# A change to a kernel

A Trainium2 kernel in Tile for eight cores. Each change is traced through the code before it is run; then its result is given, and at the end why.

## The inputs

From the reference program:

~~~python
kernel_name = 'mk_conv_seq_d2_conv_nchw192_r2_2932e1'
~~~

The reference program's inputs, by name, type and shape, before any split over the cores:

~~~text
x: bfloat16 [8, 96, 64, 64]
L0_conv_router_w: bfloat16 [4, 96]
L0_conv_router_b: bfloat16 [4]
L0_conv_fc1_w: bfloat16 [4, 192, 96]
L0_conv_fc1_b: bfloat16 [4, 192]
L0_conv_fc2_w: bfloat16 [4, 96, 192]
L0_conv_fc2_b: bfloat16 [4, 96]
L0_conv_scale: bfloat16 [1]
L1_conv_gamma: bfloat16 [96]
L1_conv_beta: bfloat16 [96]
L1_conv_W_in: bfloat16 [96, 384]
L1_conv_conv_w: bfloat16 [192, 4]
L1_conv_conv_b: bfloat16 [192]
L1_conv_W_xproj: bfloat16 [192, 38]
L1_conv_W_dt: bfloat16 [6, 192]
L1_conv_b_dt: bfloat16 [192]
L1_conv_A_log: bfloat16 [192, 16]
L1_conv_D: bfloat16 [192]
L1_conv_W_out: bfloat16 [192, 96]
~~~

## The kernel

This version passes the check below. Lines that stand in the diff are not repeated here, as marked.

~~~python
import concourse.bass as bass
import concourse.tile as tile
from concourse import mybir
from concourse.kernels.custom_comms.mesh import tile_mesh_allgather_device
BF = mybir.dt.bfloat16
F32 = mybir.dt.float32
ALU = mybir.AluOpType
AF = mybir.ActivationFunctionType
AX = mybir.AxisListType
L = 4096
C = 96
E = 4
HID = 192
DI = 192
NS = 16
T = 1024
NCH = L // T
def input_shard_spec():
    return {"x": (("core_a", "core_b", "hbm"), None, None, None)}
def kernel(tc, ins, outs):
    nc = tc.nc
    PS = bass.MemoryType.PSUM
    DR = bass.MemoryType.DRAM
    out = outs[0]
# ... lines 25 to 39 stand in the diff
        idb = cst.tile([128, 128], BF, name="idb")
        nc.vector.tensor_copy(idb[:], idf[:])
        xv = ins["x"][0].rearrange("c h w -> c (h w)")
# ... lines 43 to 50 stand in the diff
            for (k, r0, r1, e, h0) in ((3 * p, 0, 128, 2 * p, 0), (3 * p + 1, 0, 64, 2 * p, 128), (3 * p + 1, 64, 128, 2 * p + 1, 128), (3 * p + 2, 0, 128, 2 * p + 1, 0)):
                n = r1 - r0
                nc.scalar.dma_start(w1n[r0:r1, k, :], w1[e, h0:h0 + n, :])
                nc.scalar.dma_start(w2n[:, k, r0:r1], w2[e, :, h0:h0 + n])
                nc.gpsimd.dma_start(b1n[r0:r1, k:k + 1], b1v[e, h0:h0 + n, :])
        w1T = cst.tile([96, 6, 128], BF, name="w1T")
        w2T = cst.tile([128, 8, C], BF, name="w2T")
        nc.vector.memset(w2T[:], 0.0)
        for k in range(6):
            q = pst()
            mm(q[0:96, 0:128], w1n[:, k, :], idb[:])
            nc.scalar.copy(w1T[:, k, :], q[0:96, 0:128])
        for e in range(4):
            kf = 3 * (e // 2) + (0 if e % 2 == 0 else 2)
            kh = 3 * (e // 2) + 1
            q = pst()
            mm(q[:, 0:96], w2n[:, kf, :], idb[0:96, 0:96])
            nc.vector.tensor_copy(w2T[:, 2 * e, :], q[:, 0:96])
            q = pst()
            mm(q[:, 0:96], w2n[:, kh, :], idb[0:96, 0:96])
            s = slice(0, 64) if e % 2 == 0 else slice(64, 128)
            nc.vector.tensor_copy(w2T[s, 2 * e + 1, :], q[s, 0:96])
        b1f = cst.tile([128, 6], F32, name="b1f")
        nc.vector.tensor_copy(b1f[:], b1n[:])
        rwn = cst.tile([4, C], BF, name="rwn")
        nc.gpsimd.dma_start(rwn[:], ins["L0_conv_router_w"][:, :])
        rwT = cst.tile([96, 4], BF, name="rwT")
        q = pst()
        mm(q[0:96, 0:4], rwn[:], idb[0:4, 0:4])
        nc.vector.tensor_copy(rwT[:], q[0:96, 0:4])
        rbb = cst.tile([128, 4], BF, name="rbb")
        nc.gpsimd.dma_start(rbb[:], ins["L0_conv_router_b"][:].partition_broadcast(128))
        scb = cst.tile([128, 1], BF, name="scb")
        nc.gpsimd.dma_start(scb[:], ins["L0_conv_scale"][:].partition_broadcast(128))
        scf = cst.tile([128, 1], F32, name="scf")
        nc.vector.tensor_copy(scf[:], scb[:])
        b2r = cst.tile([1, 4 * C], BF, name="b2r")
        nc.gpsimd.dma_start(b2r[:], ins["L0_conv_fc2_b"][:, :].rearrange("e c -> (e c)").unsqueeze(0))
        ones = cst.tile([1, 128], BF, name="ones")
# ... lines 90 to 106 stand in the diff
                nc.gpsimd.dma_start(t[p0:p1, :], src[s0:s0 + p1 - p0].unsqueeze(1))
            f = cst.tile([128, 1], F32, name=name)
            nc.vector.tensor_copy(f[:], t[:])
            return f
        FR = ((0, 128, 0),)
        MR = ((0, 64, 128), (64, 128, 128))
        cbF = col("cbF", ins["L1_conv_conv_b"], FR)
        cbM = col("cbM", ins["L1_conv_conv_b"], MR)
        bdF = col("bdF", ins["L1_conv_b_dt"], FR)
        bdM = col("bdM", ins["L1_conv_b_dt"], MR)
        dF = col("dF", ins["L1_conv_D"], FR)
        dM = col("dM", ins["L1_conv_D"], MR)
        gmb = cst.tile([96, 2], BF, name="gmb")
        nc.gpsimd.dma_start(gmb[:, 0:1], ins["L1_conv_gamma"][:].unsqueeze(1))
        nc.gpsimd.dma_start(gmb[:, 1:2], ins["L1_conv_beta"][:].unsqueeze(1))
        gmf = cst.tile([96, 2], F32, name="gmf")
        nc.vector.tensor_copy(gmf[:], gmb[:])
        dgF = cst.tile([128, 128], BF, name="dgF")
        dgM = cst.tile([128, 128], BF, name="dgM")
        nc.vector.tensor_scalar(dgF[:], idf[:], dF[:], None, ALU.mult)
        nc.vector.tensor_scalar(dgM[:], idf[:], dM[:], None, ALU.mult)
        wx = ins["L1_conv_W_xproj"]
        wxF = cst.tile([128, 38], BF, name="wxF")
        nc.gpsimd.dma_start(wxF[:], wx[0:128, :])
        wxMf = cst.tile([128, 38], BF, name="wxMf")
        wxMr = cst.tile([128, 38], BF, name="wxMr")
        nc.vector.memset(wxMf[:], 0.0)
        nc.vector.memset(wxMr[:], 0.0)
        nc.gpsimd.dma_start(wxMf[0:64, :], wx[128:192, :])
        nc.gpsimd.dma_start(wxMr[64:128, :], wx[128:192, :])
        wdt = ins["L1_conv_W_dt"]
        wdF = cst.tile([6, 128], BF, name="wdF")
        nc.gpsimd.dma_start(wdF[:], wdt[:, 0:128])
        wdMf = cst.tile([6, 128], BF, name="wdMf")
        wdMr = cst.tile([6, 128], BF, name="wdMr")
        nc.vector.memset(wdMf[:], 0.0)
        nc.vector.memset(wdMr[:], 0.0)
        nc.gpsimd.dma_start(wdMf[:, 0:64], wdt[:, 128:192])
        nc.gpsimd.dma_start(wdMr[:, 64:128], wdt[:, 128:192])
        def negA(name, rows):
            t = cst.tile([128, NS], BF, name=name + "_b")
            for (p0, p1, s0) in rows:
                nc.gpsimd.dma_start(t[p0:p1, :], ins["L1_conv_A_log"][s0:s0 + p1 - p0, :])
            f = cst.tile([128, NS], F32, name=name)
            nc.scalar.activation(f[:], t[:], AF.Exp)
            nc.vector.tensor_scalar(f[:], f[:], -1.0, None, ALU.mult)
            return f
        AF_ = negA("AF", FR)
        AM_ = negA("AM", MR)
        dgA = {}
        for X, A_ in (("F", AF_), ("M", AM_)):
            t = cst.tile([128, NS, 128], BF, name="dgA" + X)
            for n in range(NS):
                nc.vector.tensor_scalar(t[:, n, :], idf[:], A_[:, n:n + 1], None, ALU.mult)
            dgA[X] = t
        dgA["R"] = dgA["F"]
        wo = ins["L1_conv_W_out"]
        woF = cst.tile([128, C], BF, name="woF")
        woM = cst.tile([64, C], BF, name="woM")
        nc.gpsimd.dma_start(woF[:], wo[0:128, :])
        nc.gpsimd.dma_start(woM[:], wo[128:192, :])
        nc.vector.tensor_scalar(woF[:], woF[:], 0.5, None, ALU.mult)
        nc.vector.tensor_scalar(woM[:], woM[:], 0.5, None, ALU.mult)
# ... lines 170 to 176 stand in the diff
        zd1 = dr.tile([64, L], BF, name="zd1")
        scr = {d: dr.tile([NCH, NS, T], BF, name="scr" + d) for d in "fr"}
# ... lines 179 to 269 stand in the diff
        def rv(i0, p, k):
# ... lines 271 to 457 stand in the diff
~~~

## The check

Each version is built for the chip and then run in the instruction-level simulator with its race detector on. The run must end, and the outputs must be finite and agree with the reference within bounds. A version can fail by a data race, a semaphore race, a deadlock, NaN or inf, wrong values, a read of memory that it has not written, or a refusal by the build. The simulator fills memory that was never written with NaN and refuses most reads of bytes that still belong to an earlier tile. Tile gives a tile its slot at its first write; tiles of one tag take their slots in the order in which the code first writes them, while other ready work may be reordered; a deadlock over slots is found when the kernel is built.

## Change 1, to the kernel above

~~~diff
--- before.py
+++ after.py
@@ -25,15 +25,17 @@
     from contextlib import ExitStack
     with ExitStack() as es:
         cst = es.enter_context(tc.tile_pool(name="cst", bufs=1))
-        wk = es.enter_context(tc.tile_pool(name="wk", bufs=2))
+        wk = es.enter_context(tc.tile_pool(name="wk", bufs=1))
         sc = es.enter_context(tc.tile_pool(name="sc", bufs=2))
         psm = es.enter_context(tc.tile_pool(name="psm", bufs=2, space=PS))
         psy = es.enter_context(tc.tile_pool(name="psy", bufs=1, space=PS))
         dr = es.enter_context(tc.tile_pool(name="dr", bufs=1, space=DR))
         def mm(o, l, r, start=True, stop=True):
             nc.tensor.matmul(o, lhsT=l, rhs=r, start=start, stop=stop)
-        def pst(shape=(128, 512)):
-            return psm.tile(list(shape), F32, name="mm", tag="mm")
+        def pst():
+            return psm.tile([128, 1024], F32, name="pt", tag="pt")
+        def lnexp():
+            nc.scalar.preload_act_table_set("natural_log_exp_and_others")
         idf = cst.tile([128, 128], F32, name="idf")
         nc.vector.memset(idf[:], 1.0)
         nc.gpsimd.affine_select(idf[:], idf[:], pattern=[[-1, 128]], compare_op=ALU.is_equal, fill=0.0, base=0, channel_multiplier=1)
@@ -43,8 +45,9 @@
         w1 = ins["L0_conv_fc1_w"]
         w2 = ins["L0_conv_fc2_w"]
         b1 = ins["L0_conv_fc1_b"]
-        w1n = cst.tile([128, 6, C], BF, name="w1n")
-        w2n = cst.tile([96, 6, 128], BF, name="w2n")
+        tmp = sc.tile([128, 4096], BF, name="ct", tag="ct", bufs=2)
+        w1n = tmp[:, 0:576].rearrange("p (k c) -> p k c", c=C)
+        w2n = tmp[0:96, 576:1344].rearrange("p (k c) -> p k c", c=128)
         b1n = cst.tile([128, 6], BF, name="b1n")
         b1v = b1[:, :].unsqueeze(2)
         for p in range(2):
@@ -90,17 +93,13 @@
         nc.vector.memset(ones[:], 1.0)
         win = cst.tile([96, 384], BF, name="win")
         nc.sync.dma_start(win[:], ins["L1_conv_W_in"][:, :])
-        cwb = cst.tile([96, 192, 4], BF, name="cwb")
-        nc.gpsimd.dma_start(cwb[:], ins["L1_conv_conv_w"][:, :].rearrange("e k -> (e k)").partition_broadcast(96))
+        cwb = tmp[0:96, 1344:2112].rearrange("p (e k) -> p e k", k=4)
+        nc.gpsimd.dma_start(tmp[0:96, 1344:2112], ins["L1_conv_conv_w"][:, :].rearrange("e k -> (e k)").partition_broadcast(96))
         wtF = cst.tile([96, 4, 128], BF, name="wtF")
-        wtMf = cst.tile([96, 4, 128], BF, name="wtMf")
-        wtMr = cst.tile([96, 4, 128], BF, name="wtMr")
-        nc.vector.memset(wtMf[:], 0.0)
-        nc.vector.memset(wtMr[:], 0.0)
+        wtM = cst.tile([96, 4, 64], BF, name="wtM")
         for k in range(4):
             nc.vector.tensor_tensor(wtF[:, k, :], win[:, 0:128], cwb[:, 0:128, k], ALU.mult)
-            nc.vector.tensor_tensor(wtMf[:, k, 0:64], win[:, 128:192], cwb[:, 128:192, k], ALU.mult)
-            nc.vector.tensor_tensor(wtMr[:, k, 64:128], win[:, 128:192], cwb[:, 128:192, k], ALU.mult)
+            nc.vector.tensor_tensor(wtM[:, k, :], win[:, 128:192], cwb[:, 128:192, k], ALU.mult)
         def col(name, src, bc_rows):
             t = cst.tile([128, 1], BF, name=name + "_b")
             for (p0, p1, s0) in bc_rows:
@@ -170,7 +169,8 @@
         xn = cst.tile([96, L + 6], BF, name="xn")
         nc.vector.memset(xn[:, 0:3], 0.0)
         nc.vector.memset(xn[:, L + 3:L + 6], 0.0)
-        yst = {X: cst.tile([128, L], BF, name="y" + X) for X in "FMR"}
+        yA = cst.tile([128, L], BF, name="yA")
+        yM = cst.tile([128, L], BF, name="yM")
         st = {X: cst.tile([128, NS], BF, name="st" + X) for X in "FMR"}
         x1d = dr.tile([128, L // 128, C], F32, name="x1d")
         zd0 = dr.tile([128, L], BF, name="zd0")
@@ -179,91 +179,117 @@
         dgd = {d: dr.tile([128, NS, 2, 4, 128], BF, name="dgd" + d) for d in "fr"}
         alls = dr.tile([8, 96, L], BF, name="alls")
         mined = dr.tile([96, L], BF, name="mined")
-        zt = sc.tile([128, 4, 2, 4, 128], BF, name="dg", tag="dg", bufs=3)
+        zt = sc.tile([128, 2, 2, 4, 128], BF, name="dg", tag="dg", bufs=6)
         nc.vector.memset(zt[:], 0.0)
         for d in "fr":
-            for g in range(4):
-                nc.sync.dma_start(dgd[d][:, 4 * g:4 * g + 4], zt[:])
-        def moe(c):
-            xs = wk.tile([96, T], BF, name="xs")
-            nc.sync.dma_start(xs[:], xv[:, c * T:(c + 1) * T])
-            x1T = wk.tile([128, 8, C], F32, name="x1T", bufs=1)
-            lg = pst()
-            lgv = lg[:, 0:32].rearrange("p (j e) -> p j e", e=4)
-            for j in range(8):
-                mm(lgv[:, j, :], xs[:, j * 128:j * 128 + 128], rwT[:])
-            l = wk.tile([128, 8, 4], F32, name="l")
-            nc.vector.tensor_tensor(l[:], lgv, rbb[:].unsqueeze(1).broadcast_to([128, 8, 4]), ALU.add)
-            m = wk.tile([128, 6, 8], F32, name="m")
-            tt = nc.vector.tensor_tensor
-            tt(m[:, 0], l[:, :, 0], l[:, :, 1], ALU.max)
-            tt(m[:, 1], l[:, :, 0], l[:, :, 1], ALU.min)
-            tt(m[:, 2], l[:, :, 2], l[:, :, 3], ALU.max)
-            tt(m[:, 3], l[:, :, 2], l[:, :, 3], ALU.min)
-            tt(m[:, 4], m[:, 0], m[:, 2], ALU.max)
-            tt(m[:, 5], m[:, 0], m[:, 2], ALU.min)
-            tt(m[:, 1], m[:, 1], m[:, 3], ALU.max)
-            tt(m[:, 5], m[:, 5], m[:, 1], ALU.max)
-            g = wk.tile([128, 8, 4], F32, name="g")
-            d = wk.tile([128, 8, 4], F32, name="d")
-            tt(m[:, 4], m[:, 4], m[:, 5], ALU.add)
-            nc.vector.scalar_tensor_tensor(d[:], m[:, 4].unsqueeze(2).broadcast_to([128, 8, 4]), -0.5, l[:], ALU.mult, ALU.add)
-            nc.scalar.activation(d[:], d[:], AF.Tanh)
-            nc.vector.tensor_scalar(d[:], d[:], 0.5, 0.5, ALU.mult, ALU.add)
-            tt(g[:], l[:], m[:, 5].unsqueeze(2).broadcast_to([128, 8, 4]), ALU.is_ge)
-            tt(g[:], g[:], d[:], ALU.mult)
-            nc.vector.tensor_scalar(g[:], g[:], scf[:], None, ALU.mult)
-            st6 = wk.tile([128, 8, 6], F32, name="st6")
-            mv = wk.tile([128, 8, 2], F32, name="mv")
-            for hf in range(2):
-                hid = wk.tile([128, 6, 512], BF, name="hid", bufs=1)
+            for g in range(8):
+                nc.sync.dma_start(dgd[d][:, 2 * g:2 * g + 2], zt[:])
+        tt = nc.vector.tensor_tensor
+        def moe_pieces(c):
+            S = {}
+            def p0():
+                xs = wk.tile([96, T], BF, name="xs")
+                nc.sync.dma_start(xs[:], xv[:, c * T:(c + 1) * T])
+                S["xs"] = xs
+                lg = pst()
+                lgv = lg[:, 0:32].rearrange("p (j e) -> p j e", e=4)
+                for j in range(8):
+                    mm(lgv[:, j, :], xs[:, j * 128:j * 128 + 128], rwT[:])
+                l = wk.tile([128, 8, 4], F32, name="l")
+                tt(l[:], lgv, rbb[:].unsqueeze(1).broadcast_to([128, 8, 4]), ALU.add)
+                m = wk.tile([128, 6, 8], F32, name="m")
+                tt(m[:, 0], l[:, :, 0], l[:, :, 1], ALU.max)
+                tt(m[:, 1], l[:, :, 0], l[:, :, 1], ALU.min)
+                tt(m[:, 2], l[:, :, 2], l[:, :, 3], ALU.max)
+                tt(m[:, 3], l[:, :, 2], l[:, :, 3], ALU.min)
+                tt(m[:, 4], m[:, 0], m[:, 2], ALU.max)
+                tt(m[:, 5], m[:, 0], m[:, 2], ALU.min)
+                tt(m[:, 1], m[:, 1], m[:, 3], ALU.max)
+                tt(m[:, 5], m[:, 5], m[:, 1], ALU.max)
+                g = wk.tile([128, 8, 4], F32, name="g")
+                d = wk.tile([128, 8, 4], F32, name="d")
+                tt(m[:, 4], m[:, 4], m[:, 5], ALU.add)
+                nc.vector.scalar_tensor_tensor(d[:], m[:, 4].unsqueeze(2).broadcast_to([128, 8, 4]), -0.5, l[:], ALU.mult, ALU.add)
+                tt(g[:], l[:], m[:, 5].unsqueeze(2).broadcast_to([128, 8, 4]), ALU.is_ge)
+                nc.vector.tensor_scalar(g[:], g[:], scf[:], 0.5, ALU.mult, ALU.mult)
+                hid = wk.tile([128, 6, T], BF, name="hid", tag="hid")
+                S["hid"], S["g"] = hid, g
                 for k in range(6):
                     q = pst()
-                    mm(q[:], w1T[:, k, :], xs[:, hf * 512:hf * 512 + 512])
+                    for hf in range(2):
+                        mm(q[:, hf * 512:hf * 512 + 512], w1T[:, k, :], xs[:, hf * 512:hf * 512 + 512])
                     nc.scalar.activation(hid[:, k, :], q[:], AF.Gelu, bias=b1f[:, k:k + 1])
-                for jh in range(4):
-                    j = hf * 4 + jh
+                nc.scalar.activation(d[:], d[:], AF.Tanh)
+                lnexp()
+                nc.vector.scalar_tensor_tensor(g[:], d[:], 1.0, g[:], ALU.add, ALU.mult)
+            def p1():
+                xs, hid, g = S["xs"], S["hid"], S["g"]
+                x1T = wk.tile([128, 8, C], F32, name="x1T")
+                mv = wk.tile([128, 8, 2], F32, name="mv")
+                st6 = wk.tile([128, 8, 6], F32, name="st6")
+                S["x1T"], S["mv"] = x1T, mv
+                for hf in range(2):
+                    ygs = []
+                    for jp in range(2):
+                        q = pst()
+                        for jh in range(2):
+                            j = hf * 4 + jp * 2 + jh
+                            b = jh * 512
+                            js = slice(j * 128, j * 128 + 128)
+                            mm(q[:, b:b + 384], ones[:], b2r[:], True, False)
+                            for e in range(4):
+                                kf = 3 * (e // 2) + (0 if e % 2 == 0 else 2)
+                                kh = 3 * (e // 2) + 1
+                                o = q[:, b + e * 96:b + e * 96 + 96]
+                                mm(o, hid[:, kf, js], w2T[:, 2 * e, :], False, False)
+                                mm(o, hid[:, kh, js], w2T[:, 2 * e + 1, :], False, e == 3)
+                        for jh in range(2):
+                            j = hf * 4 + jp * 2 + jh
+                            b = jh * 512
+                            yg = wk.tile([128, 4, C], BF, name="yg", bufs=4)
+                            tt(yg[:], q[:, b:b + 384].rearrange("p (e c) -> p e c", c=C), g[:, j, :].unsqueeze(2).broadcast_to([128, 4, C]), ALU.mult)
+                            ygs.append(yg)
                     q = pst()
-                    mm(q[:, 384:480], xs[:, j * 128:j * 128 + 128], idb[0:96, 0:96])
-                    mm(q[:, 0:384], ones[:], b2r[:], True, False)
-                    for e in range(4):
-                        kf = 3 * (e // 2) + (0 if e % 2 == 0 else 2)
-                        kh = 3 * (e // 2) + 1
-                        o = q[:, e * 96:e * 96 + 96]
-                        mm(o, hid[:, kf, jh * 128:jh * 128 + 128], w2T[:, 2 * e, :], False, False)
-                        mm(o, hid[:, kh, jh * 128:jh * 128 + 128], w2T[:, 2 * e + 1, :], False, e == 3)
-                    acc = x1T[:, j, :]
-                    nc.vector.tensor_copy(acc, q[:, 384:480])
-                    for e in range(4):
-                        nc.vector.scalar_tensor_tensor(acc, q[:, e * 96:e * 96 + 96], g[:, j, e:e + 1], acc, ALU.mult, ALU.add)
-                    nc.vector.bn_stats(st6[:, j, :], acc)
-                    nc.vector.bn_aggr(mv[:, j, :], st6[:, j, :])
-            nc.sync.dma_start(x1d[:, c * 8:c * 8 + 8, :], x1T[:])
-            rs = wk.tile([128, 8, 2], F32, name="rs")
-            nc.vector.tensor_scalar(rs[:, :, 0], mv[:, :, 1], 1e-5, None, ALU.add)
-            nc.scalar.activation(rs[:, :, 0], rs[:, :, 0], AF.Sqrt)
-            nc.vector.reciprocal(rs[:, :, 0], rs[:, :, 0])
-            nc.vector.scalar_tensor_tensor(rs[:, :, 1], mv[:, :, 0], -1.0, rs[:, :, 0], ALU.mult, ALU.mult)
-            for jj in range(2):
+                    for jj in range(4):
+                        j = hf * 4 + jj
+                        o = q[:, jj * 96:jj * 96 + 96]
+                        mm(o, xs[:, j * 128:j * 128 + 128], idb[0:96, 0:96], True, False)
+                        for e in range(4):
+                            mm(o, idb[:], ygs[jj][:, e, :], False, e == 3)
+                    nc.scalar.copy(x1T[:, hf * 4:hf * 4 + 4, :].rearrange("p j c -> p (j c)"), q[:, 0:384])
+                    for jj in range(4):
+                        j = hf * 4 + jj
+                        nc.vector.bn_stats(st6[:, j, :], q[:, jj * 96:jj * 96 + 96])
+                        nc.vector.bn_aggr(mv[:, j, :], st6[:, j, :])
+                nc.sync.dma_start(x1d[:, c * 8:c * 8 + 8, :], x1T[:])
+            def p2():
+                x1T, mv = S["x1T"], S["mv"]
+                rs = wk.tile([128, 8, 2], F32, name="rs")
+                nc.vector.tensor_scalar(rs[:, :, 0], mv[:, :, 1], 1e-5, None, ALU.add)
+                nc.scalar.activation(rs[:, :, 0], rs[:, :, 0], AF.Ln)
+                nc.scalar.activation(rs[:, :, 0], rs[:, :, 0], AF.Exp, scale=-0.5)
+                nc.vector.scalar_tensor_tensor(rs[:, :, 1], mv[:, :, 0], -1.0, rs[:, :, 0], ALU.mult, ALU.mult)
                 q = pst()
-                for j in range(4 * jj, 4 * jj + 4):
+                for j in range(8):
                     xh = wk.tile([128, C], BF, name="xh", bufs=4)
                     nc.vector.tensor_scalar(xh[:], x1T[:, j, :], rs[:, j, 0:1], rs[:, j, 1:2], ALU.mult, ALU.add)
-                    mm(q[0:96, (j % 4) * 128:(j % 4) * 128 + 128], xh[:], idb[:])
-                nc.vector.tensor_scalar(xn[:, 3 + c * T + jj * 512:3 + c * T + jj * 512 + 512], q[0:96, :], gmf[:, 0:1], gmf[:, 1:2], ALU.mult, ALU.add)
+                    mm(q[0:96, j * 128:j * 128 + 128], xh[:], idb[:])
+                nc.vector.tensor_scalar(xn[:, 3 + c * T:3 + c * T + T], q[0:96, :], gmf[:, 0:1], gmf[:, 1:2], ALU.mult, ALU.add)
+            return [p0, p1, p2]
         def zproj(c):
+            s0 = c * T
+            q = pst()
             for hf in range(2):
-                s0 = c * T + hf * 512
-                q = pst()
-                mm(q[:], win[:, 192:320], xn[:, 3 + s0:3 + s0 + 512])
-                z = wk.tile([128, 512], BF, name="z0")
-                nc.scalar.activation(z[:], q[:], AF.Silu)
-                nc.sync.dma_start(zd0[:, s0:s0 + 512], z[:])
-                q = pst()
-                mm(q[0:64, :], win[:, 320:384], xn[:, 3 + s0:3 + s0 + 512])
-                z = wk.tile([64, 512], BF, name="z1")
-                nc.scalar.activation(z[:], q[0:64, :], AF.Silu)
-                nc.sync.dma_start(zd1[:, s0:s0 + 512], z[:])
+                mm(q[:, hf * 512:hf * 512 + 512], win[:, 192:320], xn[:, 3 + s0 + hf * 512:3 + s0 + hf * 512 + 512])
+            z = wk.tile([128, T], BF, name="zo0")
+            nc.scalar.activation(z[:], q[:], AF.Silu)
+            nc.sync.dma_start(zd0[:, s0:s0 + T], z[:])
+            q = pst()
+            for hf in range(2):
+                mm(q[0:64, hf * 512:hf * 512 + 512], win[:, 320:384], xn[:, 3 + s0 + hf * 512:3 + s0 + hf * 512 + 512])
+            z = wk.tile([64, T], BF, name="zo1")
+            nc.scalar.activation(z[:], q[0:64, :], AF.Silu)
+            nc.sync.dma_start(zd1[:, s0:s0 + T], z[:])
         def fw(i0, p, k):
             s = i0 + p + k
             return xn[:, s:s + 1023:2]
@@ -271,187 +297,321 @@
             s = 3 + (L - 1 - i0 - p) + 3 - k
             e = s - 1023
             return xn[:, s:(e if e >= 0 else None):-2]
-        def prep(i):
-            R = {}
+        PB = {"F": 1, "M": 1, "R": 2}
+        def prep_pieces(i, R, zch=()):
             i0 = i * T
-            for X in "FRM":
-                R["xr" + X] = wk.tile([128, 2, 512], BF, name="xr" + X, bufs=1)
-                R["dts" + X] = wk.tile([128, 512], F32, name="dts" + X, bufs=1)
-                R["dte" + X] = wk.tile([128, 512], BF, name="dte" + X, bufs=1)
-                R["dto" + X] = wk.tile([128, 512], BF, name="dto" + X, bufs=1)
-                R["uT" + X] = wk.tile([128, 2, 4, 128], BF, name="uT" + X, bufs=1)
-            for X in "FRM":
-                for p in range(2):
+            db = {}
+            def p0():
+                for X in "FRM":
+                    R["xr" + X] = wk.tile([128, 2, 512], BF, name="xr" + X, bufs=PB[X])
                     q = pst()
-                    for k in range(4):
-                        if X == "M":
-                            mm(q[:], wtMf[:, k, :], fw(i0, p, k), k == 0, False)
-                            mm(q[:], wtMr[:, k, :], rv(i0, p, k), False, k == 3)
-                        else:
-                            mm(q[:], wtF[:, k, :], (fw if X == "F" else rv)(i0, p, k), k == 0, k == 3)
-                    nc.scalar.activation(R["xr" + X][:, p, :], q[:], AF.Silu, bias=(cbM if X == "M" else cbF)[:])
-            db = {}
-            for d, X, w in (("f", "F", wxMf), ("r", "R", wxMr)):
-                xr, xm = R["xr" + X], R["xrM"]
-                db[d] = wk.tile([38, 2, 512], BF, name="db" + d, bufs=1)
-                for p in range(2):
+                    for p in range(2):
+                        ps = slice(p * 512, p * 512 + 512)
+                        for k in range(4):
+                            if X == "M":
+                                mm(q[0:64, ps], wtM[:, k, :], fw(i0, p, k), k == 0, k == 3)
+                                mm(q[64:128, ps], wtM[:, k, :], rv(i0, p, k), k == 0, k == 3)
+                            else:
+                                mm(q[:, ps], wtF[:, k, :], (fw if X == "F" else rv)(i0, p, k), k == 0, k == 3)
+                    nc.scalar.activation(R["xr" + X][:].rearrange("p a b -> p (a b)"), q[:], AF.Silu, bias=(cbM if X == "M" else cbF)[:])
+                for c in zch:
+                    zproj(c)
+                lnexp()
+            def p1():
+                for d, X, w in (("f", "F", wxMf), ("r", "R", wxMr)):
+                    xr, xm = R["xr" + X], R["xrM"]
+                    db[d] = wk.tile([38, 2, 512], BF, name="db" + d)
                     q = pst()
-                    mm(q[0:38, :], wxF[:], xr[:, p, :], True, False)
-                    mm(q[0:38, :], w[:], xm[:, p, :], False, True)
-                    nc.vector.tensor_copy(db[d][:, p, :], q[0:38, :])
-                nc.sync.dma_start(scr[d][i], db[d][22:38, :, :].rearrange("n p j -> n (p j)"))
+                    for p in range(2):
+                        ps = slice(p * 512, p * 512 + 512)
+                        mm(q[0:38, ps], wxF[:], xr[:, p, :], True, False)
+                        mm(q[0:38, ps], w[:], xm[:, p, :], False, True)
+                    nc.vector.tensor_copy(db[d][:].rearrange("p a b -> p (a b)"), q[0:38, :])
+                    nc.sync.dma_start(scr[d][i], db[d][22:38, :, :].rearrange("n p j -> n (p j)"))
+                    q = pst()
+                    for blk in range(4):
+                        bs = slice(blk * 128, blk * 128 + 128)
+                        mm(q[:, blk * 32:blk * 32 + 32], xr[:, 0, bs], wxF[:, 6:38], True, False)
+                        mm(q[:, blk * 32:blk * 32 + 32], xm[:, 0, bs], w[:, 6:38], False, True)
+                    bt = wk.tile([128, 4, 32], BF, name="bt")
+                    nc.vector.tensor_copy(bt[:].rearrange("p a b -> p (a b)"), q[:, 0:128])
+                    cb = wk.tile([128, 4, 16], F32, name="cb")
+                    tt(cb[:], bt[:, :, 0:16], bt[:, :, 16:32], ALU.mult)
+                    cs = wk.tile([128, 4], F32, name="cs")
+                    nc.vector.tensor_reduce(cs[:], cb[:], axis=AX.X, op=ALU.add)
+                    dc = wk.tile([128, 4, 128], BF, name="dc" + d, bufs=2 if d == "r" else 1)
+                    for blk in range(4):
+                        nc.vector.tensor_scalar(dc[:, blk, :], idb[:], cs[:, blk:blk + 1], None, ALU.mult)
+                    R["dc" + d] = dc
+            def scat(d):
                 for p in range(2):
                     for blk in range(4):
                         base = dgd[d][0, 0, p, blk, 0:1]
                         dst = bass.AP(base.tensor, base.offset, [[1024, NS], [NS * 1024 + 1, 128]])
                         nc.sync.dma_start(dst, db[d][6:22, p, blk * 128:blk * 128 + 128])
+            us = {}
+            def p2():
+                dts = {}
+                for X in "FMR":
+                    dt = wk.tile([128, 2, 512], F32, name="dt", bufs=1)
+                    dts[X] = dt
+                    q = pst()
+                    for p in range(2):
+                        ps = slice(p * 512, p * 512 + 512)
+                        if X == "M":
+                            mm(q[:, ps], wdMf[:], db["f"][0:6, p, :], True, False)
+                            mm(q[:, ps], wdMr[:], db["r"][0:6, p, :], False, True)
+                        else:
+                            mm(q[:, ps], wdF[:], db["f" if X == "F" else "r"][0:6, p, :])
+                    nc.scalar.activation(dt[:].rearrange("p a b -> p (a b)"), q[:], AF.Softplus, bias=(bdM if X == "M" else bdF)[:])
+                    R["dts" + X] = wk.tile([128, 512], F32, name="dts" + X, bufs=PB[X])
+                    R["dte" + X] = wk.tile([128, 512], BF, name="dte" + X, bufs=PB[X])
+                    R["dto" + X] = wk.tile([128, 512], BF, name="dto" + X, bufs=PB[X])
+                    u = wk.tile([128, 2, 512], BF, name="u", bufs=3)
+                    us[X] = u
+                    tt(u[:], dt[:], R["xr" + X][:], ALU.mult)
+                    nc.gpsimd.tensor_tensor(R["dts" + X][:], dt[:, 0, :], dt[:, 1, :], ALU.add)
+                    nc.gpsimd.tensor_copy(R["dto" + X][:], dt[:, 1, :])
+                    nc.gpsimd.tensor_copy(R["dte" + X][:], dt[:, 0, :])
+                lnexp()
+            def p3():
+                for X in "FMR":
+                    R["uT" + X] = wk.tile([128, 2, 4, 128], BF, name="uT" + X, bufs=PB[X])
+                    q = pst()
+                    for p in range(2):
+                        for blk in range(4):
+                            bs = slice(blk * 128, blk * 128 + 128)
+                            mm(q[:, p * 512 + blk * 128:p * 512 + blk * 128 + 128], us[X][:, p, bs], idb[:])
+                    nc.scalar.copy(R["uT" + X][:].rearrange("p a b c -> p (a b c)"), q[:])
+            return p0, p1, (lambda: scat("f")), p2, p3, (lambda: scat("r"))
+        def fin(c, hf):
+            s0 = c * T + hf * 512
+            s = slice(s0, s0 + 512)
+            e = L - 1 - s0 - 512
+            r = slice(L - 1 - s0, e if e >= 0 else None, -1)
+            fb = wk.tile([128, 6 * T], BF, name="hid", tag="hid")
+            x1 = fb[:, 0:768].bitcast(F32).rearrange("p (j c) -> p j c", c=C)
+            nc.sync.dma_start(x1, x1d[:, s0 // 128:s0 // 128 + 4, :])
+            z0 = fb[0:128, 1024:1536]
+            nc.sync.dma_start(z0, zd0[:, s])
+            z1 = fb[0:64, 1536:2048]
+            nc.sync.dma_start(z1, zd1[:, s])
+            g0 = fb[0:128, 2048:2560]
+            tt(g0, yA[:, s], z0, ALU.mult)
+            q = pst()
+            mm(q[0:64, 0:512], idb[:, 0:64], yM[:, s], True, False)
+            mm(q[0:64, 0:512], idb[:, 64:128], yM[:, r], False, True)
+            g1 = fb[0:64, 2560:3072]
+            tt(g1, q[0:64, 0:512], z1, ALU.mult)
+            q = pst()
+            mm(q[0:96, 0:512], woF[:], g0, True, False)
+            mm(q[0:96, 0:512], woM[:], g1, False, False)
+            for j in range(4):
+                mm(q[0:96, j * 128:j * 128 + 128], x1[:, j, :], idf[:], False, j == 3)
+            oc = fb[0:96, 3072:3584]
+            nc.scalar.copy(oc, q[0:96, 0:512])
+            nc.sync.dma_start(mined[:, s], oc)
+        RES = [dict() for _ in range(NCH)]
+        G = [(X, i, g) for i in range(NCH) for X in "FMR" for g in range(4)]
+        NG = len(G)
+        B = [dict() for _ in range(NG)]
+        def parts(X):
+            return ((0, 128, "f"),) if X == "F" else ((0, 128, "r"),) if X == "R" else ((0, 64, "f"), (64, 128, "r"))
+        def ld_dg(t, hh):
+            if t >= NG:
+                return
+            X, i, g = G[t]
+            for (p0, p1, d) in parts(X):
+                w = sc.tile([128, 2, 2, 4, 128], BF, name="dg", tag="dg", bufs=6)
+                nc.sync.dma_start(w[:], dgd[d][:, 4 * g + 2 * hh:4 * g + 2 * hh + 2])
+                B[t]["dg", d, hh] = w
+        def ld_ct(t):
+            if t >= NG:
+                return
+            X, i, g = G[t]
+            ct = sc.tile([128, 4, 2, 512], BF, name="ct", tag="ct", bufs=2)
+            for (p0, p1, d) in parts(X):
+                nc.sync.dma_start(ct[p0:p1].rearrange("p a b c -> p (a b c)"), scr[d][i, 4 * g:4 * g + 4, :].rearrange("n t -> (n t)").partition_broadcast(p1 - p0))
+            B[t]["ct"] = ct
+        def psT(t):
+            if t >= NG:
+                return
+            X, i, g = G[t]
+            R = RES[i]
+            gT = sc.tile([128, 4, 4, 128], BF, name="gT", bufs=2)
+            B[t]["gT"] = gT
+            for b2 in range(2):
                 q = pst()
+                for b in range(2):
+                    blk = 2 * b2 + b
+                    mm(q[:, b * 512:b * 512 + 512], R["dto" + X][:, blk * 128:blk * 128 + 128], dgA[X][:, 4 * g:4 * g + 4, :].rearrange("p a b -> p (a b)"))
+                nc.scalar.activation(gT[:, 2 * b2:2 * b2 + 2].rearrange("p a b c -> p (a b c)"), q[:], AF.Exp)
+        def M1(t):
+            if t >= NG:
+                return
+            X, i, g = G[t]
+            gT = B[t]["gT"]
+            tt(gT[:], gT[:], RES[i]["uT" + X][:, 0].unsqueeze(2).broadcast_to([128, 4, 4, 128]), ALU.mult)
+        def psA(t):
+            if t >= NG:
+                return
+            X, i, g = G[t]
+            R = RES[i]
+            ae = sc.tile([128, 4, 512], BF, name="ae", bufs=3)
+            B[t]["ae"] = ae
+            A_ = AM_ if X == "M" else AF_
+            for k2 in range(2):
+                for k in (2 * k2, 2 * k2 + 1):
+                    P = sc.tile([128, 512], F32, name="P", bufs=6)
+                    nc.scalar.activation(P[:], R["dts" + X][:], AF.Exp, scale=A_[:, 4 * g + k:4 * g + k + 1])
+                    B[t]["P", k] = P
+                q = pst()
+                for k in range(2):
+                    mm(q[:, k * 512:k * 512 + 512], dgA[X][:, 4 * g + 2 * k2 + k, :], R["dte" + X][:])
+                nc.scalar.activation(ae[:, 2 * k2:2 * k2 + 2].rearrange("p a b -> p (a b)"), q[:], AF.Exp)
+        def bprime(t, k):
+            if t >= NG:
+                return
+            X, i, g = G[t]
+            uT, gT = RES[i]["uT" + X], B[t]["gT"]
+            bp = psm.tile([128, 512], F32, name="bp", tag="bp")
+            B[t]["bp", k] = bp
+            for blk in range(4):
+                bs = slice(blk * 128, blk * 128 + 128)
+                for (p0, p1, d) in parts(X):
+                    w = B[t]["dg", d, k // 2]
+                    mm(bp[p0:p1, bs], gT[:, blk, k, p0:p1], w[:, k % 2, 0, blk, :], True, False)
+                for (p0, p1, d) in parts(X):
+                    w = B[t]["dg", d, k // 2]
+                    mm(bp[p0:p1, bs], uT[:, 1, blk, p0:p1], w[:, k % 2, 1, blk, :], False, True)
+        def scan(t, k):
+            X, i, g = G[t]
+            n = 4 * g + k
+            nc.vector.tensor_tensor_scan(B[t]["h"][:, k, 1:513], B[t]["P", k][:], B[t]["bp", k][:], 0.0 if i == 0 else st[X][:, n:n + 1], ALU.mult, ALU.add)
+        def yflush(t):
+            if t < 0:
+                return
+            X, i, g = G[t]
+            R = RES[i]
+            if g == 0:
+                yp = psy.tile([128, 2, 512], F32, name="yp", tag="yp")
+                B[t]["yp"] = yp
+                for p in range(2):
+                    mm(yp[:, p, :], (dgM if X == "M" else dgF)[:], R["xr" + X][:, p, :], True, False)
                 for blk in range(4):
                     bs = slice(blk * 128, blk * 128 + 128)
-                    mm(q[:, blk * 32:blk * 32 + 32], xr[:, 0, bs], wxF[:, 6:38], True, False)
-                    mm(q[:, blk * 32:blk * 32 + 32], xm[:, 0, bs], w[:, 6:38], False, True)
-                bt = wk.tile([128, 4, 32], BF, name="bt")
-                nc.vector.tensor_copy(bt[:].rearrange("p a b -> p (a b)"), q[:, 0:128])
-                cb = wk.tile([128, 4, 16], F32, name="cb")
-                nc.vector.tensor_tensor(cb[:], bt[:, :, 0:16], bt[:, :, 16:32], ALU.mult)
-                cs = wk.tile([128, 4], F32, name="cs")
-                nc.vector.tensor_reduce(cs[:], cb[:], axis=AX.X, op=ALU.add)
-                dc = wk.tile([128, 4, 128], BF, name="dc" + d, bufs=1)
-                for blk in range(4):
-                    nc.vector.tensor_scalar(dc[:, blk, :], idb[:], cs[:, blk:blk + 1], None, ALU.mult)
-                R["dc" + d] = dc
-            for X in "FRM":
-                dt = wk.tile([128, 2, 512], F32, name="dt")
-                for p in range(2):
-                    q = pst()
-                    if X == "M":
-                        mm(q[:], wdMf[:], db["f"][0:6, p, :], True, False)
-                        mm(q[:], wdMr[:], db["r"][0:6, p, :], False, True)
-                    else:
-                        mm(q[:], wdF[:], db["f" if X == "F" else "r"][0:6, p, :])
-                    nc.scalar.activation(dt[:, p, :], q[:], AF.Softplus, bias=(bdM if X == "M" else bdF)[:])
-                u = wk.tile([128, 2, 512], BF, name="u")
-                nc.vector.tensor_tensor(u[:], dt[:], R["xr" + X][:], ALU.mult)
-                nc.vector.tensor_tensor(R["dts" + X][:], dt[:, 0, :], dt[:, 1, :], ALU.add)
-                nc.gpsimd.tensor_copy(R["dte" + X][:], dt[:, 0, :])
-                nc.gpsimd.tensor_copy(R["dto" + X][:], dt[:, 1, :])
-                for p in range(2):
-                    q = pst()
-                    for blk in range(4):
-                        bs = slice(blk * 128, blk * 128 + 128)
-                        mm(q[:, bs], u[:, p, bs], idb[:])
-                    nc.scalar.copy(R["uT" + X][:, p].rearrange("p a b -> p (a b)"), q[:])
-            return R
-        def unit(X, i, R):
-            AX_ = AM_ if X == "M" else AF_
-            dA = dgA[X]
-            uT = R["uT" + X]
-            parts = ((0, 128, "f"),) if X == "F" else ((0, 128, "r"),) if X == "R" else ((0, 64, "f"), (64, 128, "r"))
-            yp = psy.tile([128, 2, 512], F32, name="yp", tag="yp")
-            for g in range(4):
-                ng = slice(4 * g, 4 * g + 4)
-                dgt = {}
-                ct = sc.tile([128, 4, 2, 512], BF, name="ct")
-                for (p0, p1, d) in parts:
-                    t = sc.tile([128, 4, 2, 4, 128], BF, name="dg", tag="dg", bufs=3)
-                    nc.sync.dma_start(t[:], dgd[d][:, ng])
-                    dgt[d] = t
-                    nc.sync.dma_start(ct[p0:p1].rearrange("p a b c -> p (a b c)"), scr[d][i, ng, :].rearrange("n t -> (n t)").partition_broadcast(p1 - p0))
-                gT = sc.tile([128, 4, 4, 128], BF, name="gT")
-                for blk in range(4):
-                    q = psm.tile([128, 512], F32, name="pt", tag="pt")
-                    mm(q[:], R["dto" + X][:, blk * 128:blk * 128 + 128], dA[:, ng, :].rearrange("p a b -> p (a b)"))
-                    nc.scalar.activation(gT[:, blk].rearrange("p a b -> p (a b)"), q[:], AF.Exp)
-                nc.vector.tensor_tensor(gT[:], gT[:], uT[:, 0].unsqueeze(2).broadcast_to([128, 4, 4, 128]), ALU.mult)
-                h = sc.tile([128, 4, 514], BF, name="h")
-                ae = sc.tile([128, 4, 512], BF, name="ae")
+                    for (p0, p1, d) in parts(X):
+                        mm(yp[p0:p1, 0, bs], R["uT" + X][:, 0, blk, p0:p1], R["dc" + d][:, blk, :], False, False)
+                if X != "M" and i >= 2:
+                    for p in range(2):
+                        if X == "F":
+                            rhs = yA[:, i * T + p:i * T + p + 1023:2]
+                        else:
+                            s = L - 1 - i * T - p
+                            e = s - 1023
+                            rhs = yA[:, s:(e if e >= 0 else None):-2]
+                        mm(yp[:, p, :], idb[:], rhs, False, False)
+            else:
+                yp = B[t - 1]["yp"]
+                B[t]["yp"] = yp
+            for k in range(4):
+                last = g == 3 and k == 3
+                mm(yp[:, 0, :], idb[:], B[t]["ae"][:, k, :], False, last)
+                mm(yp[:, 1, :], idb[:], B[t]["hc"][:, k, :], False, last)
+            if g == 3:
+                if X == "M":
+                    nc.scalar.copy(yM[:, i * T:(i + 1) * T].rearrange("p (j t) -> p t j", t=2), yp[:])
+                elif X == "F":
+                    nc.scalar.copy(yA[:, i * T:(i + 1) * T].rearrange("p (j t) -> p t j", t=2), yp[:])
+                else:
+                    s = L - 1 - i * T
+                    e = s - T
+                    nc.scalar.copy(yA[:, s:(e if e >= 0 else None):-1].rearrange("p (j t) -> p t j", t=2), yp[:])
+        def poolstuff(t):
+            if t < 0 or t >= NG:
+                return
+            X, i, g = G[t]
+            b = B[t]
+            if i < NCH - 1:
+                nc.gpsimd.tensor_copy(st[X][:, 4 * g:4 * g + 4], b["h"][:, :, 512])
+            hc = sc.tile([128, 4, 512], BF, name="hc", bufs=2)
+            b["hc"] = hc
+            ke = b["kd"]
+            nc.gpsimd.tensor_tensor(hc[:], b["h"][:, :, 1:513], b["ct"][:, :, 1, :], ALU.mult)
+            nc.gpsimd.tensor_tensor(b["ae"][:, 0:ke], b["ae"][:, 0:ke], b["ct"][:, 0:ke, 0, :], ALU.mult)
+        def step(t, fill, kd):
+            ld_ct(t)
+            ld_dg(t + 1, 0)
+            psT(t + 1)
+            yflush(t - 2)
+            live = 0 <= t < NG
+            if live:
+                X, i, g = G[t]
+                h = sc.tile([128, 4, 514], BF, name="h", bufs=2)
+                B[t]["h"] = h
+                B[t]["kd"] = kd
                 if i == 0:
                     nc.gpsimd.memset(h[:, :, 0:1], 0.0)
                 else:
-                    nc.gpsimd.tensor_copy(h[:, :, 0], st[X][:, ng])
-                for k in range(4):
-                    n = 4 * g + k
-                    bp = psm.tile([128, 512], F32, name="bp", tag="bp")
-                    for (p0, p1, d) in parts:
-                        for blk in range(4):
-                            bs = slice(blk * 128, blk * 128 + 128)
-                            mm(bp[p0:p1, bs], gT[:, blk, k, p0:p1], dgt[d][:, k, 0, blk, :], True, False)
-                            mm(bp[p0:p1, bs], uT[:, 1, blk, p0:p1], dgt[d][:, k, 1, blk, :], False, True)
-                    q = psm.tile([128, 512], F32, name="pt", tag="pt")
-                    mm(q[:], dA[:, n, :], R["dte" + X][:])
-                    nc.scalar.activation(ae[:, k, :], q[:], AF.Exp)
-                    P = sc.tile([128, 512], F32, name="P", bufs=4)
-                    nc.scalar.activation(P[:], R["dts" + X][:], AF.Exp, scale=AX_[:, n:n + 1])
-                    nc.vector.tensor_tensor_scan(h[:, k, 1:513], P[:], bp[:], 0.0 if i == 0 else st[X][:, n:n + 1], ALU.mult, ALU.add)
-                hc = sc.tile([128, 4, 512], BF, name="hc")
-                nc.vector.tensor_tensor(ae[:], ae[:], h[:, :, 0:512], ALU.mult)
-                if i < NCH - 1:
-                    nc.gpsimd.tensor_copy(st[X][:, ng], h[:, :, 512])
-                nc.gpsimd.tensor_tensor(hc[:], h[:, :, 1:513], ct[:, :, 1, :], ALU.mult)
-                nc.gpsimd.tensor_tensor(ae[:], ae[:], ct[:, :, 0, :], ALU.mult)
-                for k in range(4):
-                    n = 4 * g + k
-                    mm(yp[:, 0, :], idb[:], ae[:, k, :], n == 0, False)
-                    mm(yp[:, 1, :], idb[:], hc[:, k, :], n == 0, False)
-            dg = dgM if X == "M" else dgF
-            for (p0, p1, d) in parts:
-                for blk in range(4):
-                    bs = slice(blk * 128, blk * 128 + 128)
-                    mm(yp[p0:p1, 0, bs], uT[:, 0, blk, p0:p1], R["dc" + d][:, blk, :], False, False)
-            for p in range(2):
-                mm(yp[:, p, :], dg[:], R["xr" + X][:, p, :], False, True)
-            nc.scalar.copy(yst[X][:, i * T:(i + 1) * T].rearrange("p (j t) -> p t j", t=2), yp[:])
-        def fin(c):
-            for hf in range(2):
-                s0 = c * T + hf * 512
-                s = slice(s0, s0 + 512)
-                e = L - 1 - s0 - 512
-                r = slice(L - 1 - s0, e if e >= 0 else None, -1)
-                x1 = wk.tile([128, 4, C], F32, name="x1")
-                nc.sync.dma_start(x1[:], x1d[:, s0 // 128:s0 // 128 + 4, :])
-                z0 = wk.tile([128, 512], BF, name="z0")
-                nc.sync.dma_start(z0[:], zd0[:, s])
-                z1 = wk.tile([64, 512], BF, name="z1")
-                nc.sync.dma_start(z1[:], zd1[:, s])
-                q = pst()
-                mm(q[:], idb[:], yst["F"][:, s], True, False)
-                mm(q[:], idb[:], yst["R"][:, r], False, True)
-                g0 = wk.tile([128, 512], BF, name="g0")
-                nc.vector.tensor_tensor(g0[:], q[:], z0[:], ALU.mult)
-                q = pst()
-                mm(q[0:64, :], idb[:, 0:64], yst["M"][:, s], True, False)
-                mm(q[0:64, :], idb[:, 64:128], yst["M"][:, r], False, True)
-                g1 = wk.tile([64, 512], BF, name="g1")
-                nc.vector.tensor_tensor(g1[:], q[0:64, :], z1[:], ALU.mult)
-                q = pst()
-                mm(q[0:96, :], woF[:], g0[:], True, False)
-                mm(q[0:96, :], woM[:], g1[:], False, False)
-                for j in range(4):
-                    mm(q[0:96, j * 128:j * 128 + 128], x1[:, j, :], idf[:], False, j == 3)
-                oc = wk.tile([96, 512], BF, name="oc")
-                nc.scalar.copy(oc[:], q[0:96, :])
-                nc.sync.dma_start(mined[:, s], oc[:])
-        moe(0)
-        moe(3)
-        pr = prep(0)
-        for i in range(NCH):
-            unit("F", i, pr)
-            if i == 0:
-                zproj(0)
-                zproj(3)
-                moe(1)
-                moe(2)
-                zproj(1)
-                zproj(2)
-            unit("M", i, pr)
-            if i == 3:
-                fin(3)
-            unit("R", i, pr)
-            if i == 2:
-                fin(1)
-                fin(2)
-            pr = prep(i + 1) if i < NCH - 1 else None
-        fin(0)
+                    nc.gpsimd.tensor_copy(h[:, :, 0], st[X][:, 4 * g:4 * g + 4])
+            poolstuff(t - 1)
+            if live:
+                scan(t, 0)
+                scan(t, 1)
+                bprime(t, 2)
+            M1(t + 1)
+            if live:
+                scan(t, 2)
+                bprime(t, 3)
+            psA(t + 1)
+            if live:
+                scan(t, 3)
+                ae = B[t]["ae"]
+                tt(ae[:], ae[:], h[:, :, 0:512], ALU.mult)
+                if kd < 4:
+                    tt(ae[:, kd:4], ae[:, kd:4], B[t]["ct"][:, kd:4, 0, :], ALU.mult)
+            ld_dg(t + 1, 1)
+            for f in fill:
+                f()
+            bprime(t + 1, 0)
+            bprime(t + 1, 1)
+        FILL = {}
+        def at(t, *fs):
+            FILL.setdefault(t, []).extend(fs)
+        m1, m2 = moe_pieces(1), moe_pieces(2)
+        at(0, m1[0])
+        at(1, m1[1])
+        at(2, m1[2])
+        at(3, m2[0])
+        at(4, m2[1])
+        at(5, m2[2])
+        for i in range(1, NCH):
+            p0, p1, sf, p2, p3, sr = prep_pieces(i, RES[i], {1: (0, 3), 2: (1, 2), 3: ()}[i])
+            b0 = 12 * (i - 1)
+            at(b0 + 7, p0)
+            at(b0 + 8, p1, sf)
+            at(b0 + 9, p2)
+            at(b0 + 10, p3)
+            at(b0 + 11, sr)
+        at(34, lambda: fin(2, 0))
+        at(35, lambda: fin(2, 1))
+        at(38, lambda: fin(1, 0))
+        at(39, lambda: fin(1, 1))
+        at(46, lambda: fin(3, 0))
+        at(47, lambda: fin(3, 1))
+        EN = mybir.EngineType
+        with tc.manual_schedule(engines={EN.PE, EN.Activation, EN.DVE, EN.Pool}):
+            for c in (0, 3):
+                for f in moe_pieces(c):
+                    f()
+            p0, p1, sf, p2, p3, sr = prep_pieces(0, RES[0])
+            for f in (p0, p1, sf, sr, p2, p3):
+                f()
+            for t in range(-1, NG + 2):
+                f = FILL.get(t, [])
+                step(t, f, 4 if f else 3)
+            fin(0, 0)
+            fin(0, 1)
         tile_mesh_allgather_device(tc, alls[:, :, :], mined[:, :], replica_groups=[list(range(8))])
         for r in range(8):
             nc.sync.dma_start(out[r].rearrange("c h w -> c (h w)"), alls[r])
~~~

### Trace

1. Hunks in order.
   - Pools: `wk` drops to `bufs=1`; `pst()` becomes a [128, 1024] F32 tile of tag "pt"; `lnexp()` is new.
   - Weights: `w1n`, `w2n` and `cwb` become views of `tmp`, a tile of tag "ct".
   - Conv weights: `wtMf`/`wtMr` become one `wtM` of 64 columns.
   - `yst` becomes `yA` and `yM`.
   - `zt` and "dg" are halved, with bufs=6.
   - `moe`, `prep`, `unit` and `fin` become pieces driven by `step(t, ...)` under `tc.manual_schedule` for four engines.

2. PSUM space. "pt" is 4096 B, so 2 banks × 2 = 4. "bp" is 1 × 2 = 2. "yp" is 2 × 1 = 2. The total is 8 banks, and the Trainium skill gives 8.

3. SBUF space, bytes per partition with 32 B padding.
   - cst: about 43,040. The large parts are yA and yM 16,384, xn 8,224, dgA 8,192, and w1T and w2T 3,072.
   - wk: 76,960. xs 2,048; l, m, g, d 576; hid 12,288; x1T 3,072; mv, st6 256; yg 3,072; rs 64; xh 768; zo0/zo1 4,096; xr 8,192; db 4,096; bt, cb, cs 544; dc 3,072; dt 4,096; dts 8,192; dte and dto 8,192; u 6,144; uT 8,192.
   - sc: 90,176. ct 16,384; dg 24,576; gT 8,192; ae 12,288; P 12,288; h 8,256; hc 8,192.
   - The sum is 210,176 against about 208 KiB. It fits with about 2,600 B left.

4. `tmp` views: is any byte read unwritten? `w1n` takes columns 0–575, `w2n` 576–1343 of 96 rows, `cwb` 1344–2111. The (k, r0, r1) loop fills rows 0–127 of `w1n` for all six k, and all 128 columns of `w2n`. The ranges are disjoint. The later `ct` tiles have the same 8192 B size, and `tmp` is last read by the `wtF`/`wtM` products.

5. Conv for M: `mm(q[0:64, ps], wtM..., k == 0, k == 3)` interleaves with `mm(q[64:128, ps], ...)` in one bank. Does the second start erase the first group? The first covers quadrants 0–1, the second 2–3; the skill states clearing per bank × quadrant. The groups stay independent. `bprime` interleaves M the same way, and for F each blk finishes before the next blk's start, so the bank-wide clear touches only complete sums.

6. `moe`: `mm(q[:, b:b + 384], ones[:], b2r[:], True, False)` opens bank jh; the eight later matmuls only add. The x1 tile does each jj completely (start, four adds) before the next start. For gates, 0.5·scale·mask·(tanh+1) equals the former 0.5·tanh+0.5 times scale. Ln then Exp with scale -0.5 gives 1/sqrt. `yg` has 4 slots; hf=1 rewrites them after hf=0's identity matmuls, which precede it on PE. `tt(yg[:], q..., g...)` has one PSUM input, which is legal.

7. Slots in `step`, with t = -1, 0, 13.
   - "dg": for M each half takes 2 tiles. At step t, t holds 4 and `ld_dg(t + 1, 0)` takes 2, which is 6. `ld_dg(t + 1, 1)` follows `bprime(t, 3)`, the last reader of t. No circular wait.
   - "P": 6. P(t+1,0) and P(t+1,1) take the two slots of P(t-1,2) and P(t-1,3); P(t+1,2) needs `scan(t, 0)`, issued earlier on DVE.
   - "bp": `bprime(t, 2)` needs `scan(t, 0)`, whose operands were issued in step t-1.
   - "ae": ae(t+1) reuses ae(t-2), read by `yflush(t - 2)` earlier in that step. gT(t+1) reuses gT(t-1), done in step t-1.
   - "h" and "hc": h(t) reuses h(t-2), last read by `poolstuff(t-2)` in step t-1. hc(t-1) reuses hc(t-3), read in step t-1.
   - "ct": ct(t) reuses ct(t-2), last read by the same poolstuff.
   Step -1 runs only `psT(0)`, `M1(0)`, `psA(0)` and `bprime(0, 0..1)`; steps 48 and 49 drain `poolstuff(47)`, `yflush(46)` and `yflush(47)`.

8. Single-buffered `R` tiles. For i=1, p0 at step 7 rewrites xrF and xrM. Their last old readers are the g==0 flushes, t=0 at step 2 and t=4 at step 6. p1 at step 8 rewrites dcf (read last in step 6); dcr has 2 slots because R's flush comes at step 10. p2 at step 9 rewrites dts, dte, dto of M, read in `psA(7)`/`psT(7)` at step 6. p3 at step 10 rewrites uTM, read last in `bprime(7, 3)` at step 7. R tiles have two slots. New values are first needed at step 11: dto from 9, uT from 10. Each old reader precedes its overwrite on its own engine's list, so no slot cycle appears.

9. DRAM reuse. `scat("f")` at step 8 overwrites dgd["f"] after its last load, t=7 half 1 at step 6. `scat("r")` at step 11 follows the load of t=11 at step 10. Chunk 1 reads f from step 11 and r from step 15. The 16 zeroing DMAs of 2 rows cover all 16 states.

10. `yA`: does F or R read an unwritten part? R at i=0, 1 writes chunks 3, 2; F writes 0, 1. At i=2, F reads chunk 2, copied by `yflush(23)` in step 25; F's read is in step 26. R at i=2 reads chunk 1, written by F i=1. For R at i=3, p=1, s=1022 and e=-1 becomes None, giving 512 elements. The identity matmul adds the old half into `yp` before the copy overwrites it.

11. `fin` times. fin(2) at 34 needs M i=2 (t=31, flush 33). fin(1) at 38 needs R i=2 (t=35, flush 37). fin(3) at 46 needs M i=3 (t=43, flush 45). fin(0) follows flush 49. zd0 and zd1 are written at steps 7 and 19. `fb` shares the "hid" slot: 768 bf16 columns make 384 floats, and the fields up to 3584 do not overlap.

12. `ae` halves: DVE multiplies `ae[:, kd:4]` by C and Pool `ae[:, 0:ke]` with `ke = b["kd"]`, so each k is multiplied once. Pool's share is in step t+1, before the flush at t+2.

13. `preload_act_table_set` and `manual_schedule` are builder calls whose bodies do not stand here. Softplus and Silu still need correct sets, and the skill says that the back end places the loads. Nothing printed shows a refusal.

14. Weighing: every slot has an earlier-issued release, each moved read follows its write, and space closes by about 2,600 B. The riskiest new access is the reuse of `yA` as both sum input and output. It is closed by `mm(yp[:, p, :], idb[:], rhs, False, False)` at step 26 after the copy of step 25. The remaining risks are the thin space margin and the ordering call. A pass is forecast.

Verdict before the run: it passes the check (chance of passing: 77 in 100).

### Result

The version produced NaN or inf.

~~~text
concourse.bass_interp.WorkerFailure: Worker process crashed during simulation: 2 (exit code 1), 3 (exit code 1), 4 (exit code 1), 6 (exit code 1), 7 (exit code 1), 8 (exit code 1)
Worker 2 raised bass_rust.NonfiniteError: scrr_333 has 524288 nan elements, 100%
(The other workers' errors are in this exception's `raised`, and on stderr.)
~~~

## Trying a fix

The message says that a read of `scrr_333` found 524288 elements, all NaN. The whole-partition load in `ld_ct` reads 4 × 1024 elements for 128 partitions, which is 524288, and only unit R does that on `scr["r"]`. The new loop starts with `step(-1, ...)`, whose first call is `ld_ct(t)`. Its guard tests only `t >= NG`, so `G[-1]` gives Python's last entry, `("R", 3, 3)`, and the load reads `scr["r"][3, 12:16]`. Chunk 3 is written by `p1` of `prep_pieces(3, ...)` at step 32; before step -1 only chunk 0 is written. A repair must skip negative t here, as `yflush` and `poolstuff` already do. Guarding the function keeps the prologue. The other unguarded helpers in step -1 get `t + 1`, which is 0, so they need no such guard.

~~~diff
--- before.py
+++ after.py
@@ -427,5 +427,5 @@
                 B[t]["dg", d, hh] = w
         def ld_ct(t):
-            if t >= NG:
+            if t < 0 or t >= NG:
                 return
             X, i, g = G[t]
~~~

Step -1 then issues no `ct` load, and the first one is `ld_ct(0)`, which reads chunk 0 after `p1` wrote it. The patch adds no tile and no space; it removes one extra `ct` tile. `B[47]["ct"]` is still set at step 47. Slot order, single-buffered tiles and the `yA` reuse recount as sound, but no step after -1 is shown to have run, so a second fault in the long rewrite remains possible. Chance of passing: 80 in 100.

The patched version passed the check.

The run confirms that the guard closes the fault and that no second one lay behind it for this check; the patched version was not run on a chip. The patch cures the fault: it removes a read that should not exist, adds no order and gives up no overlap or part of the change. Of the other helpers whose argument can be negative, `yflush` (given `t - 2`) and `poolstuff` (given `t - 1`) are already guarded, so no other place needs mending.

## Why change 1 failed

The deciding rule comes from the check's text: memory never written holds NaN, and a read of it can fail the version, as this load's did. A Python index of -1 counts from the end of the list, so the prefetch did not fail at `G[-1]` but chose a real unit, of a chunk that nothing had yet produced.

Before the change, `unit` loaded `ct` inside its own loop over g, for the chunk i that the driver passed to it, so no negative index arose.

The loaded tile is never used: `poolstuff` returns for t < 0, and `B[47]["ct"]` is replaced by `ld_ct(47)` before its readers. On a chip the load would only bring in unused bytes, so only the checker objects (not run).

The trace in hindsight. Step 7 went wrong: "Step -1 runs only `psT(0)`, `M1(0)`, `psA(0)` and `bprime(0, 0..1)`". It set out to trace t = -1 but omitted `ld_ct(t)`, the first line of `step`, as well as the two `ld_dg` calls for t = 0. That list treats `ld_ct` as if it returned for a negative t, though its printed guard differs from those of `yflush` and `poolstuff`.

Step 9 traced the order of `dgd` writes and reads but never did the same for `scr`. Step 14's "each moved read follows its write" is therefore false: the `ct` load of step -1 came before its chunk's write. The PSUM total of step 2 holds, as do the slot distances given in step 7, and the passing run of the patched version agrees with them.

To carry over. When a loop is turned into a software pipeline that starts at a negative index, substitute that index into every call of the first steps, whether the helper gets `t` or an offset of it, and see whether its guard covers a negative value: in Python a negative index silently counts from the end of the list, and a prefetch may then read memory that is not yet written.
